# A change to a kernel

A Trainium2 kernel in raw Bass. Each change is traced through the code before it is run; then its result is given, and at the end why.

## The inputs

From the reference program:

~~~python
kernel_name = 'mk_perceiver_d1_seqx_r2_296b6e'
~~~

The reference program's inputs, by name, type and shape:

~~~text
x: float32 [32, 32, 512]
ctx_1024: float32 [32, 257, 512]
mask_BxS2_bf1: bool [32, 257]
L0_xattn_Wq: float32 [512, 512]
L0_xattn_bq: float32 [512]
L0_xattn_Wk: float32 [512, 512]
L0_xattn_bk: float32 [512]
L0_xattn_Wv: float32 [512, 512]
L0_xattn_bv: float32 [512]
L0_xattn_Wo: float32 [512, 512]
L0_xattn_bo: float32 [512]
L0_attn_Wqkv: float32 [1536, 512]
L0_attn_bqkv: float32 [1536]
L0_attn_Wout: float32 [512, 512]
L0_attn_bout: float32 [512]
L0_attn_gamma: float32 [512]
L0_attn_beta: float32 [512]
L0_ffn_gate_w: float32 [64, 512]
L0_ffn_shared_wg: float32 [256, 512]
L0_ffn_shared_wu: float32 [256, 512]
L0_ffn_shared_wd: float32 [512, 256]
L0_ffn_expert_wg: float32 [64, 256, 512]
L0_ffn_expert_wu: float32 [64, 256, 512]
L0_ffn_expert_wd: float32 [64, 512, 256]
~~~

## The kernel

This version passes the check below. Parts that the changes do not touch are left out, as marked.

~~~python
from contextlib import ExitStack
import numpy as np
import concourse.bass as bass
from concourse import mybir
F32 = mybir.dt.float32
F32R = mybir.dt.float32r
I32 = mybir.dt.int32
U32 = mybir.dt.uint32
U8 = mybir.dt.uint8
ALU = mybir.AluOpType
ACT = mybir.ActivationFunctionType
AX = mybir.AxisListType
P = 128
NB, L, D = 32, 32, 512
S = 257
S1 = S - 1
DC = D // P
NH, HD = 16, 32
HG = P // HD
T = NB * L
NT = T // P
BT = P // L
E, K, I, CAP = 64, 8, 256, 512
IC = I // P
SCALE = float(1.0 / np.sqrt(HD))
FILL = float(1e8 * np.sqrt(HD))
OPEN = 3e38
LN_EPS, FEAT_EPS = 1e-5, 1e-4
BLK = 2 * P
JB = T // BLK
NI = E + T * K // BLK
PADTOK = float(T)
C_ID, C_ONE, C_TRI, C_CAU, C_IE, C_P = 0, P, 2 * P, 3 * P, 4 * P, 4 * P + E
C_N = C_P + 1
def constants():
    c = np.zeros((P, C_N), np.float32)
    r = np.arange(P)
    c[:, C_ID:C_ID + P] = np.eye(P)
    c[:, C_ONE:C_ONE + P] = 1
    c[:, C_TRI:C_TRI + P] = r[:, None] < r[None, :]
    c[:, C_CAU:C_CAU + P] = ((r[:, None] // L == r[None, :] // L) & (r[:, None] <= r[None, :])) * np.float32(SCALE)
    c[:, C_IE:C_IE + E] = np.arange(E)
# ... lines 43 to 49 stand in the diff
SHARED_LAST = [("down", 3)]
STEPS = [n for s in sorted(POST) for n in POST[s]]
BANK = {n: i % 2 for i, n in enumerate(STEPS)}
NTH = {n: i // 2 for i, n in enumerate(STEPS)}
PER = [sum(1 for n in STEPS if BANK[n] == b) for b in (0, 1)]
PRE = {4: "norm", 18: "xT", 20: "q"}
BIAS = 2
EARLY = 5
def wait(eng, sem, value, inc=None):
    if type(value) is int:
        if value > 0:
            eng.wait_ge(sem, value)
    else:
        eng.wait_ge(sem, value)
        if inc is not None:
            eng.sem_inc(inc, 1)
def stage_a(nc, d):
    with ExitStack() as ctx:
        def sb(name, shape, dt=F32):
            return ctx.enter_context(nc.sbuf_tensor(name, shape, dt))
        def sem(name):
            return ctx.enter_context(nc.semaphore(name))
        bank = [ctx.enter_context(nc.psum_tensor(f"bank{i}", [P, 512], F32)) for i in range(8)]
        kv_ps, sc_ps, at_ps, av_ps, px = bank[0:2], bank[2:4], bank[4], bank[5], bank[6:8]
        cn = d.cn
        ident, ones, tri = cn[:, C_ID:C_ID + P], cn[:, C_ONE:C_ONE + P], cn[:, C_TRI:C_TRI + P]
        causal, iota_e, pidx = cn[:, C_CAU:C_CAU + P], cn[:, C_IE:C_IE + E], cn[:, C_P:C_P + 1]
        wq = sb("wq", [P, DC, D])
        raw = sb("raw", [P, DC, D])
        wkh, wkl = sb("wkh", [P, DC, D], F32R), sb("wkl", [P, DC, D], F32R)
        wvh, wvl = sb("wvh", [P, DC, D], F32R), sb("wvl", [P, DC, D], F32R)
        wo = sb("wo", [P, DC, D])
        wqkv = sb("wqkv", [P, DC, 3 * D])
        wout = sb("wout", [P, DC, D])
# ... lines 84 to 86 left out
        rowb = sb("rowb", [P, 5, D])
# ... lines 88 to 93 left out
        warm = sb("warm_a", [1, 1])
        kt = d.kt
        vb = [d.vb, sb("vb1", [P, 2, D])]
        nl = [sb(f"nl{i}", [P, DC]) for i in range(2)]
        vlc = sb("vlc", [P, DC, NB])
        qb = [sb(f"qb{i}", [P, DC, P]) for i in range(2)]
        prob = d.prob
        mx, nbias, rs, rr = sb("mx", [P, DC]), sb("nbias", [P, DC]), sb("rs", [P, DC]), sb("rr", [P, DC])
        att = sb("att", [P, 2, D])
        ot = sb("ot", [P, DC, P])
        qt = sb("qt", [P, DC, P])
        xa = sb("xa", [P, D])
        xat = sb("xat", [P, DC, P])
        st, mv = sb("st", [P, 6]), sb("mv", [P, 2])
        vep, rstd, half = sb("vep", [P, 1]), sb("rstd", [P, 1]), sb("half", [P, 1])
        xr, x1, xn = sb("xr", [P, D]), sb("x1", [P, D]), sb("xn", [P, D])
        x1b, x2 = sb("x1b", [P, D]), sb("x2", [P, D])
        y = x1b
        xt = sb("xt", [P, DC, P])
        ott = xt
# ... lines 114 to 123 stand in the diff
        oh = sb("oh", [P, K, E])
        pad = oh[:, :, :].rearrange("p k e -> p (k e)")[:, 0:2 * E].rearrange("p (e w) -> p e w", w=2)
        mask, msum = sb("mask", [P, E]), sb("msum", [P, E])
        tok, ad, a8 = sb("tok", [P, 1]), sb("ad", [P, E]), sb("a8", [P, K])
        idx, entry = d.idx, d.entry
        flat = [a[:, :, :].rearrange("p c s -> p (c s)") for a in (craw[0], craw[1], qb[0], qt, qb[1], xat)]
        sx, sy = [a[:, 0:D] for a in flat[:4]], [a[:, D:2 * D] for a in flat[:2]] + flat[4:]
        sxt = [wq[:, j, :].rearrange("p (c n) -> p c n", c=DC) for j in range(2)]
        sh = [wq[:, 2, j * I:(j + 1) * I] for j in range(2)]
        sht = [wq[:, 3, j * I:(j + 1) * I].rearrange("p (c n) -> p c n", c=IC) for j in range(2)]
        sd_ps = [at_ps, av_ps]
        s_sl = [sem(f"shared_rows_in{j}") for j in range(SHA)]
        s_sT, s_sTc, s_sgu, s_sth, s_sh = (sem(n) for n in ("shared_xT", "shared_xT_copied", "shared_gu", "shared_tanh", "shared_h"))
        s_shT, s_shTc, s_sd, s_sy, s_ss = (sem(n) for n in ("shared_hT", "shared_hT_copied", "shared_down", "shared_added", "shared_stored"))
        s_cn, s_wq, s_wk, s_wv, s_ctl, s_wrest = (sem(n) for n in ("cn_in", "wq_in", "wk_in", "wv_in", "ctl_in", "wrest_in"))
        s_ctx = [sem(f"ctx_in{i}") for i in range(2)]
        s_xa, s_xr = sem("xa_in"), sem("xr_in")
        s_pad, s_padtok, s_pads = sem("pad_set"), sem("pad_tokens_set"), sem("pad_stored")
        s_vlps, s_vlsb, s_nl = sem("vl_projected"), sem("vl_copied"), sem("last_negated")
        s_zero = sem("zeros_set")
# ... lines 144 to 152 left out
        s_px = [sem(f"px_written{i}") for i in range(2)]
        s_xe = [sem(f"px_read{i}") for i in range(2)]
# ... lines 155 to 159 left out
        tick = sem("tick")
# ... lines 161 to 163 left out
        def body(front, prev, t, nxt, per_batch, on_post, on_pre, on_shared=None):
            for b in range(BT):
                for k in range(6):
# ... lines 167 to 170 left out
                    if prev:
                        for n in POST.get(s, ()):
                            on_post(n, t - 1)
                    if on_shared is not None:
                        for n, j in SHARED.get(s, ()):
# ... lines 176 to 183 left out
        def px_wait(eng, n, t, inc=None):
            wait(eng, s_px[BANK[n]], t * PER[BANK[n]] + NTH[n] + 1, inc)
        def xe_wait(eng, n, t, inc=None):
            wait(eng, s_xe[BANK[n]], t * PER[BANK[n]] + NTH[n] + 1, inc)
# ... lines 188 to 193 left out
        def _(sp):
# ... lines 195 to 197 left out
            sp.dma_start(raw[:, :, :], d.wk).then_inc(s_wk, 16)
            def load_ctx(t, b, first=False):
                n = BT * t + b
                par = b % 2
                wait(sp, s_cl, n - 1, tick)
                wait(sp, s_m, n - 1, tick)
# ... lines 204 to 211 left out
            sp.dma_start(raw[:, :, :], d.wv).then_inc(s_wv, 16)
# ... lines 213 to 219 left out
            def per_batch(t, b, k, front, nxt, prev):
# ... lines 221 to 223 left out
                if k == 2 and b == 1 and type(t) is int and t == 0:
                    for dst, src in ((wo, d.wo), (rowb, d.rowb), (wqkv, d.wqkv), (wout, d.wout), (gate, d.gate), (sgu, d.sgu), (sdn, d.sdn)):
                        sp.dma_start(dst[:, :, :], src).then_inc(s_wrest, 16)
            def on_pre(n, t):
                if n == "q":
                    wait(sp, s_pt, t + 1, tick)
# ... lines 230 to 233 left out
            def on_post(n, t):
                if n == "x3T":
                    wait(sp, s_xn, 2 * t + 2, tick)
                    sp.dma_start(d.xn[bass.ds(t * P, P), :], xn[:, :]).then_inc(s_xns, 16)
                    sp.dma_start(d.acc[bass.ds(t * P, P), :], x2[:, :]).then_inc(s_ys, 16)
                if n == "outproj":
                    xe_wait(sp, "oproj", t, tick)
# ... lines 241 to 255 left out
            def load_shared(j, x, y, landed):
                sp.wait_ge(s_xns, 16 * (j + 1))
                sp.wait_ge(s_ys, 16 * (j + 1))
                sp.dma_start(x, d.xn[j * P:(j + 1) * P, :]).then_inc(landed, 16)
# ... lines 260 to 286 left out
        def _(pool):
# ... lines 288 to 292 left out
            def root(n):
                wait(pool, s_var, n + 1, tick)
# ... lines 295 to 301 left out
            def on_post(n, t):
                if n == "oproj":
                    wait(pool, s_wrest, 16 * 7)
                    wait(pool, s_xr, 16 * (t + 1), tick)
                    nc.gpsimd.tensor_tensor(xr[:, :], xr[:, :], rowb[:, 0, :], ALU.add).then_inc(s_xb, 1)
                    root(norm_post(t, 0))
                    xe_wait(pool, "oproj", t, tick)
                    pool.wait_ge(s_blank, 16 * (NT + 1))
                    pool.sem_inc(tick, 1)
# ... lines 311 to 317 left out
                    nc.gpsimd.tensor_tensor(x1b[:, :], x1[:, :], rowb[:, 4, :], ALU.add).then_inc(s_x1b, 1)
                if n == "outproj":
                    root(norm_post(t, 1))
                    root(norm_post(t, 2))
                if n == "pos":
                    wait(pool, s_idx, t + 1, tick)
                    pool.wait_ge(s_pads, 16 * (NT + 1))
                    pool.sem_inc(tick, 1)
# ... lines 326 to 330 left out
        def _(act):
# ... lines 332 to 334 left out
            def high(t, b):
# ... lines 336 to 338 left out
                for c in range(DC):
                    ins = nc.scalar.activation(ch[b % 2][:, c, :], craw[b % 2][:, c, 0:S1], ACT.Identity, bias=nl[b % 2][:, c:c + 1])
                ins.then_inc(s_ch, 1)
            def q_blocks(t, b):
# ... lines 343 to 345 left out
                for i in range(HG):
                    r = slice(i * HD, (i + 1) * HD)
                    last = nc.scalar.copy(qb[b % 2][r, :, i * HD:(i + 1) * HD], qt[r, :, b * L:(b + 1) * L])
                last.then_inc(s_qb, 1)
            act.wait_ge(s_pt, 1)
            nc.scalar.copy(xat[:, :, :], sc_ps[0][:, :].rearrange("p (c n) -> p c n", c=DC)).then_inc(s_pte, 1)
# ... lines 352 to 359 left out
            def per_batch(t, b, k, front, nxt, prev):
# ... lines 361 to 377 left out
                if k == 4 and carried:
                    for j in range(2):
                        wait(act, s_tr, 2 * (n - 1) + j + 1)
                        nc.scalar.copy(att[:, j, :], at_ps[:, :]).then_inc(s_at, 1)
                if k == 5 and front:
                    values(n, b, k)
                if k == 5 and front and b == 3 and nxt:
                    q_blocks(t + 1, 0)
            def values(n, b, k):
                wait(act, s_kv, 6 * n + k + 1)
                wait(act, s_av, n - 1)
                nc.scalar.copy(vb[b % 2][:, k - 4, :], kv_ps[k % 2][:, :]).then_inc(s_ve, 1)
            def on_pre(n, t):
                if n == "xT":
                    wait(act, s_pt, t + 1)
                    wait(act, s_pq, t)
                    nc.scalar.copy(xat[:, :, :], sc_ps[0][:, :].rearrange("p (c n) -> p c n", c=DC)).then_inc(s_pte, 1)
            def on_post(n, t):
                out = px[BANK[n]] if n in BANK else None
                done = s_xe[BANK[n]]
# ... lines 398 to 406 stand in the diff
                    nc.scalar.activation(mn[:, j, :], mn[:, j, :], ACT.Exp).then_inc(s_e, 1)
                if n == "router":
                    wait(act, s_v8, t + 1)
                    nc.scalar.activation(e8[:, :], v8[:, :], ACT.Exp, scale=-1.0).then_inc(s_e8, 1)
            def on_shared(n, j):
                k = j % 2
                if n == "xT":
                    act.wait_ge(s_sT, j + 1)
                    nc.scalar.copy(sxt[k], sc_ps[k][:, :].rearrange("p (c n) -> p c n", c=DC)).then_inc(s_sTc, 1)
                if n == "gu":
                    act.wait_ge(s_sgu, j + 1)
                    nc.scalar.activation(sh[k], kv_ps[k][:, 0:I], ACT.Tanh, scale=0.5).then_inc(s_sth, 1)
                if n == "hT":
                    act.wait_ge(s_shT, j + 1)
                    nc.scalar.copy(sht[k], sc_ps[k][:, 0:I].rearrange("p (c n) -> p c n", c=IC)).then_inc(s_shTc, 1)
            passes(act, per_batch, on_post, on_pre, on_shared)
        @block.vector
        def _(dve):
# ... lines 425 to 431 stand in the diff
                dve.drain()
                V.bn_stats(st[:, :], src[:, :])
                dve.drain()
                V.bn_aggr(mv[:, :], st[:, :])
                dve.drain()
                V.tensor_scalar(vep[:, :], mv[:, 1:2], LN_EPS, None, ALU.add).then_inc(s_var, 1)
                wait(dve, s_rstd, count + 1)
                ins = V.tensor_scalar(dst[:, :], src[:, :], mv[:, 0:1], rstd[:, 0:1], ALU.subtract, ALU.mult)
                if ready is not None:
                    ins.then_inc(ready, 1)
            def low(t, b):
                n = BT * t + b
                wait(dve, s_ch, n + 1)
                for c in range(DC):
                    ins = V.scalar_tensor_tensor(cl[b % 2][:, c, :], craw[b % 2][:, c, 0:S1], nl[b % 2][:, c:c + 1], ch[b % 2][:, c, :].bitcast(F32),
                                                 ALU.add, ALU.subtract)
                ins.then_inc(s_cl, 1)
            def negate_last(t, b):
                wait(dve, s_ctx[b % 2], 32 * (2 * t + b // 2 + 1))
                V.tensor_scalar(nl[b % 2][:, :], craw[b % 2][:, :, S1], -1.0, None, ALU.mult).then_inc(s_nl, 1)
            def masks(t, b):
                n = BT * t + b
                wait(dve, s_ctx[b % 2], 32 * (2 * t + b // 2 + 1))
                V.tensor_scalar(cap[b % 2][:, :], mu8[b % 2][:, :], OPEN, -FILL, ALU.mult, ALU.add).then_inc(s_m, 1)
            def pre_q(t):
                wait(dve, s_pq, t + 1)
                V.tensor_tensor(qt[:, :, :], sc_ps[1][:, :].rearrange("p (c n) -> p c n", c=DC),
                                colb[:, 0, :].unsqueeze(2).to_broadcast([P, DC, P]), ALU.add).then_inc(s_pqe, 1)
# ... lines 460 to 463 left out
            V.tensor_scalar(pad[:, :, 0], pidx.to_broadcast([P, E]), PADTOK, None, ALU.add).then_inc(s_padtok, 1)
# ... lines 465 to 467 left out
            V.tensor_copy(wkh[:, :, :], raw[:, :, :])
            dve.drain()
            V.tensor_tensor(wkl[:, :, :], raw[:, :, :], wkh[:, :, :].bitcast(F32), ALU.subtract).then_inc(s_wkd, 1)
# ... lines 471 to 475 left out
            V.tensor_copy(wvh[:, :, :], raw[:, :, :])
            dve.drain()
            V.tensor_tensor(wvl[:, :, :], raw[:, :, :], wvh[:, :, :].bitcast(F32), ALU.subtract).then_inc(s_wvd, 1)
            negate_last(0, 1)
            pre_q(0)
            def scaled(t, b):
# ... lines 482 to 484 left out
                V.reciprocal(rr[:, :], rs[:, :])
                dve.drain()
                for g in range(DC):
                    ins = V.tensor_scalar(pr[:, g, :], pr[:, g, :], rr[:, g:g + 1], None, ALU.mult)
                ins.then_inc(s_pn, 1)
            def attended(t, b):
                n = BT * t + b - 1
                pb = (b - 1) % 4
                wait(dve, s_av, n + 1)
                if pb == 0:
                    t0 = t - 1 if b == 0 else t
                    wait(dve, s_px[BANK["oproj"]], (t0 - 1) * PER[BANK["oproj"]] + NTH["oproj"] + 1)
                for i in range(HG):
                    r = slice(i * HD, (i + 1) * HD)
                    ins = V.tensor_tensor(ot[r, :, pb * L:(pb + 1) * L],
                                          av_ps[r, :].rearrange("p (c n) -> p c n", c=DC)[:, :, i * HD:(i + 1) * HD],
                                          vlc[r, :, bass.ds(n, 1)].to_broadcast([HD, DC, L]), ALU.add)
                ins.then_inc(s_od, 1)
            def per_batch(t, b, k, front, nxt, prev):
                n = BT * t + b
                carried = (front or b == 0) and (b > 0 or prev)
                if k == 0 and front and (b < 3 or nxt):
                    masks(t, b + 1) if b < 3 else masks(t + 1, 0)
                if k == 2 and carried:
                    scaled(t, b)
                if k == 3 and b == 1 and type(t) is int and t == 0:
# ... lines 511 to 518 stand in the diff
                    if nxt or b < 2:
                        negate_last(t, b + 2) if b < 2 else negate_last(t + 1, b - 2)
                if k == 5 and carried:
                    attended(t, b)
                if k >= 4 and front:
                    for g in (2 * (k - 4), 2 * (k - 4) + 1):
                        wait(dve, s_sc, 4 * n + g + 1)
                        if g == 0:
                            wait(dve, s_tr, 2 * (n - 1))
                        V.tensor_tensor(prob[b % 2][:, g, :], sc_ps[g % 2][:, 0:S], cap[b % 2][:, :], ALU.min).then_inc(s_sa, 1)
                if k == 5 and front:
                    dve.drain()
                    V.tensor_reduce(mx[:, :], prob[b % 2][:, :, :], AX.X, ALU.max)
                    dve.drain()
                    V.tensor_scalar(nbias[:, :], mx[:, :], -SCALE, None, ALU.mult).then_inc(s_nb, 1)
            def on_pre(n, t):
                if n == "norm":
                    wait(dve, s_xa, 16 * (t + 1), tick)
                    norm(xa, xa, norm_pre(t), s_pre)
                if n == "q":
                    wait(dve, s_qb, 4 * t)
                    pre_q(t)
            def on_post(n, t):
                out, done = px[BANK[n]], s_xe[BANK[n]]
                if n == "oproj":
                    px_wait(dve, n, t)
                    wait(dve, s_xb, t + 1)
                    wait(dve, s_x1b, t)
                    V.tensor_tensor(x1[:, :], out[:, :], xr[:, :], ALU.add).then_inc(done, 1)
                    wait(dve, s_xns, 16 * t, tick)
                    norm(x1, xn, norm_post(t, 0), s_xn)
                if n in ("q", "k"):
                    j = "qk".index(n)
                    px_wait(dve, n, t)
                    V.tensor_tensor(mxx[:, j, :].rearrange("p (c n) -> p c n", c=DC), out[:, :].rearrange("p (c n) -> p c n", c=DC),
                                    colb[:, 3 + j, :].unsqueeze(2).to_broadcast([P, DC, P]), ALU.add).then_inc(done, 1)
                    dve.drain()
                    V.tensor_scalar(mn[:, j, :], mxx[:, j, :], 0.0, None, ALU.min).then_inc(s_mn, 1)
                    dve.drain()
                    V.tensor_scalar(mxx[:, j, :], mxx[:, j, :], 0.0, None, ALU.max)
                if n == "v":
# ... lines 560 to 589 stand in the diff
                    of = xn[:, :]
                    norm(xn, xn, norm_post(t, 1), None)
                    dve.drain()
                    V.tensor_tensor(of, of, rowb[:, 3, :], ALU.mult)
                    dve.drain()
                    wait(dve, s_x1b, t + 1)
                    V.tensor_tensor(x2[:, :], of, x1b[:, :], ALU.add)
                    norm(x2, xn, norm_post(t, 2), s_xn)
                if n == "router":
                    px_wait(dve, n, t)
                    V.tensor_copy(lg[:, :], out[:, 0:E]).then_inc(done, 1)
                    dve.drain()
                    V.max(v8[:, :], lg[:, :]).then_inc(s_v8, 1)
                    dve.drain()
                    V.max_index(i8[:, :], v8[:, :], lg[:, :])
                    dve.drain()
                    wait(dve, s_scat, 16 * K * t)
                    V.tensor_copy(f8[:, :], i8[:, :])
                    V.tensor_copy(entry[:, :, 0], tok[:, :].to_broadcast([P, K]))
                    dve.drain()
                    V.tensor_scalar(tok[:, :], tok[:, :], float(P), None, ALU.add)
                    V.tensor_tensor(oh[:, :, :], iota_e.unsqueeze(1).to_broadcast([P, K, E]), f8[:, :].unsqueeze(2).to_broadcast([P, K, E]), ALU.is_equal)
# ... lines 612 to 616 left out
                    V.reciprocal(w8[:, :], e8[:, :])
# ... lines 618 to 620 left out
                    V.reciprocal(wsum[:, :], wsum[:, :])
                    dve.drain()
                    V.tensor_scalar(entry[:, :, 1], w8[:, :], wsum[:, 0:1], None, ALU.mult)
                if n == "pos":
                    px_wait(dve, n, t)
                    V.scalar_tensor_tensor(ad[:, :], out[:, 0:E], float(E), iota_e, ALU.mult, ALU.add).then_inc(done, 1)
                    V.tensor_tensor(msum[:, :], msum[:, :], mask[:, :], ALU.add)
                    dve.drain()
                    V.tensor_tensor(oh[:, :, :], oh[:, :, :], ad[:, :].unsqueeze(1).to_broadcast([P, K, E]), ALU.mult)
# ... lines 630 to 633 left out
            def on_shared(n, j):
                k = j % 2
                if n == "gu":
                    dve.wait_ge(s_sth, j + 1)
                    V.scalar_tensor_tensor(sh[k], sh[k], 1.0, kv_ps[k][:, 0:I], ALU.add, ALU.mult)
                    dve.drain()
                    V.tensor_tensor(sh[k], kv_ps[k][:, I:2 * I], sh[k], ALU.mult).then_inc(s_sh, 1)
                if n == "down":
                    dve.wait_ge(s_sd, j + 1)
                    V.scalar_tensor_tensor(sy[j], sd_ps[k][:, :], 0.5, sy[j], ALU.mult, ALU.add).then_inc(s_sy, 1)
            dve.wait_ge(s_pads, 16 * (NT + 1))
            passes(dve, per_batch, on_post, on_pre, on_shared)
            dve.wait_ge(s_px[0], NT * PER[0] + 1)
            V.tensor_copy(d.cnt[:, :], px[0][:, 0:E]).then_inc(s_cnt, 1)
# ... lines 648 to 658 left out
            V.tensor_tensor_scan(end[:, :], ones[:, 0:E], a[:, :], 0.0, ALU.mult, ALU.add)
# ... lines 660 to 664 left out
            V.scalar_tensor_tensor(own[:, :], end[:, :], pidx, spare[:, :], ALU.is_gt, ALU.mult)
            dve.drain()
            for f, values in enumerate((iota_e, start[:, :], cnt[:, :], ones[:, 0:E])):
                V.tensor_tensor(picked[:, f, :], values, own[:, :], ALU.mult)
# ... lines 669 to 677 left out
            V.scalar_tensor_tensor(rem, block_nr, float(-BLK), held, ALU.mult, ALU.add)
            V.scalar_tensor_tensor(col[:, 3:4], block_nr, float(2 * E), e, ALU.mult, ALU.add)
            dve.drain()
            V.tensor_tensor(col[:, 3:4], col[:, 3:4], valid, ALU.mult)
            V.scalar_tensor_tensor(col[:, 1:2], rem, float(P), valid, ALU.is_gt, ALU.mult).then_inc(d.s_picked, 1)
        @block.tensor
        def _(pe):
            mm, tr = nc.tensor.matmul, nc.tensor.transpose
            def pre_t(t):
                wait(pe, s_pre, t + 1)
                for c in range(DC):
                    last = tr(sc_ps[0][:, c * P:(c + 1) * P], xa[:, c * P:(c + 1) * P], ident)
                last.then_inc(s_pt, 1)
            def pre_q(t):
                wait(pe, s_pte, t + 1)
                for g in range(DC):
                    for c in range(DC):
                        last = mm(sc_ps[1][:, g * P:(g + 1) * P], wq[:, c, g * P:(g + 1) * P], xat[:, c, :], start=c == 0, stop=c == DC - 1)
# ... lines 696 to 699 left out
            def last_values():
                pe.wait_ge(s_ctl, 16)
                for g in range(DC):
                    for c in range(DC):
                        last = mm(px[0][:, g * NB:(g + 1) * NB], raw[:, c, g * P:(g + 1) * P], ctl[:, c, :], start=c == 0, stop=c == DC - 1)
                last.then_inc(s_vlps, 1)
            def prob_t(n, b, j):
                wait(pe, s_at, 2 * (n - 1) + j)
                for g in range(DC):
                    last = tr(at_ps[:, g * P:(g + 1) * P], prob[(b - 1) % 2][:, g, j * P:(j + 1) * P], ident)
                last.then_inc(s_tr, 1)
            def per_batch(t, b, k, front, nxt, prev):
# ... lines 712 to 717 left out
                if k < 4 and front:
                    wait(pe, s_ve, 2 * n - 1 + k) if k < 2 else wait(pe, s_ke, 4 * n + k - 1)
                    out = kv_ps[k % 2][:, 0:S1]
                    for c in range(DC):
                        w = slice(k * P, (k + 1) * P)
                        mm(out, wkh[:, c, w], h[:, c, :], start=c == 0, stop=False)
                        mm(out, wkh[:, c, w], lo[:, c, :], start=False, stop=False)
                        last = mm(out, wkl[:, c, w], h[:, c, :], start=False, stop=c == DC - 1)
# ... lines 726 to 732 left out
                if k >= 4 and front:
                    wait(pe, s_ke, 4 * n + k - 1)
                    r = slice((k - 4) * P, (k - 3) * P)
                    out = kv_ps[k % 2][:, :]
                    for c in range(DC):
                        mm(out, h[:, c, r], wvh[:, c, :], start=c == 0, stop=False)
                        mm(out, h[:, c, r], wvl[:, c, :], start=False, stop=False)
                        last = mm(out, lo[:, c, r], wvh[:, c, :], start=False, stop=c == DC - 1)
# ... lines 741 to 746 left out
                if k == 5 and carried:
# ... lines 748 to 751 left out
                    for g in range(DC):
                        w = slice(g * P, (g + 1) * P)
                        mm(av_ps[:, w], vb[pb][:, 0, w], att[:, 0, w], start=True, stop=False)
                        last = mm(av_ps[:, w], vb[pb][:, 1, w], att[:, 1, w], start=False, stop=True)
                    last.then_inc(s_av, 1)
                if k >= 4 and front:
                    if k == 4:
                        wait(pe, s_qb, n + 1)
                    for g in (2 * (k - 4), 2 * (k - 4) + 1):
# ... lines 761 to 766 left out
                        mm(sc_ps[g % 2][:, 0:S], qb[b % 2][:, g, :], kt[:, g, :], start=True, stop=True).then_inc(s_sc, 1)
                if k == 4 and carried and front:
                    prob_t(n, b, 1)
                if k == 5 and b == 0 and type(t) is int and t == 0:
                    last_values()
            def on_pre(n, t):
                if n == "xT":
                    wait(pe, s_sa, 4 * (BT * (t - 1) + 3))
                    pre_t(t)
                if n == "q":
                    pre_q(t)
            def on_post(n, t):
                bk = BANK[n]
                out = px[bk]
                if n == "oproj":
                    wait(pe, s_od, BT * (t + 1))
                    pe.wait_ge(s_wrest, 16 * 7)
                if n == "x1T":
                    wait(pe, s_xn, 2 * t + 1)
                if n in ("q", "x3T"):
                    wait(pe, s_xe[BANK["x1T"]], t * PER[BANK["x1T"]] + NTH["x1T"] + 1)
                if n == "x3T":
# ... lines 789 to 803 stand in the diff
                    wait(pe, s_mask, t + 1)
                wait(pe, s_xe[bk], t * PER[bk] + NTH[n])
                if n == "oproj":
                    for c in range(DC):
                        last = mm(out[:, :], ot[:, c, :], wo[:, c, :], start=c == 0, stop=c == DC - 1)
                elif n in ("x1T", "x3T"):
                    for c in range(DC):
                        last = tr(out[:, c * P:(c + 1) * P], xn[:, c * P:(c + 1) * P], ident)
                elif n in ("q", "k"):
                    off = "qk".index(n) * D
                    for g in range(DC):
                        for c in range(DC):
                            last = mm(out[:, g * P:(g + 1) * P], wqkv[:, c, off + g * P:off + (g + 1) * P], xt[:, c, :],
                                      start=c == 0, stop=c == DC - 1)
                elif n == "v":
# ... lines 819 to 834 stand in the diff
                elif n == "router":
                    for c in range(DC):
                        last = mm(out[:, 0:E], xt[:, c, :], gate[:, c, :], start=c == 0, stop=c == DC - 1)
                elif n == "pos":
                    mm(out[:, 0:E], tri, mask[:, :], start=True, stop=False)
                    last = mm(out[:, 0:E], ones, msum[:, :], start=False, stop=True)
                last.then_inc(s_px[bk], 1)
            def on_shared(n, j):
                k = j % 2
                if n == "xT":
                    pe.wait_ge(s_sl[j], 32)
                    if j < 2:
                        pe.wait_ge(s_sa, 4 * NB)
                    else:
                        pe.wait_ge(s_shTc, j - 1)
                    for c in range(DC):
                        last = tr(sc_ps[k][:, c * P:(c + 1) * P], sx[j][:, c * P:(c + 1) * P], ident)
                    last.then_inc(s_sT, 1)
                if n == "gu":
                    if j < 2:
# ... lines 855 to 858 left out
                    for c in range(DC):
                        last = mm(kv_ps[k][:, :], sxt[k][:, c, :], sgu[:, c, :], start=c == 0, stop=c == DC - 1)
                    last.then_inc(s_sgu, 1)
                if n == "hT":
                    pe.wait_ge(s_sh, j + 1)
                    for c in range(IC):
                        last = tr(sc_ps[k][:, c * P:(c + 1) * P], sh[k][:, c * P:(c + 1) * P], ident)
                    last.then_inc(s_shT, 1)
                if n == "down":
# ... lines 868 to 872 left out
                    for c in range(IC):
                        last = mm(sd_ps[k][:, :], sht[k][:, c, :], sdn[:, c, :], start=c == 0, stop=c == IC - 1)
# ... lines 875 to 877 left out
            pe.wait_ge(s_xe[0], NT * PER[0])
            mm(px[0][:, 0:E], ones, msum[:, :], start=True, stop=True).then_inc(s_px[0], 1)
# ... lines 880 to 885 left out
class Tile:
    def __init__(self, nc, ctx, half, own):
        def sb(name, shape, dt=F32):
            return ctx.enter_context(nc.sbuf_tensor(f"{name}{half}", shape, dt))
# ... lines 890 to 892 left out
        self.xg = [sb(f"xg{i}_", [P, D]) for i in range(NX)]
        self.ys = [sb(f"ys{i}_", [P, D])[:, :] for i in range(NY - SHA)] + own
# ... lines 895 to 901 left out
def stage_b(nc, d):
    with ExitStack() as ctx:
        def sb(name, shape, dt=F32):
            return ctx.enter_context(nc.sbuf_tensor(name, shape, dt))
# ... lines 906 to 908 left out
        ident, ones = cn[:, C_ID:C_ID + P], cn[:, C_ONE:C_ONE + P]
        iota_e, pidx = cn[:, C_IE:C_IE + E], cn[:, C_P:C_P + 1]
        tiles = [Tile(nc, ctx, h, own) for h, own in enumerate((d.sx, d.sy))]
        bank = [ctx.enter_context(nc.psum_tensor(f"ebank{i}", [P, 512], F32)) for i in range(8)]
        xt_ps, gu_ps, ht_ps, y_ps = bank[0:2], bank[2:4], bank[4:6], bank[6:8]
        wgu, wd = ([sb(f"w{n}{i}", [P, a, D]) for i in range(NW - 1)] + [last] for n, a, last in (("gu", DC, d.sgu_in), ("d", IC, d.sdn_in)))
# ... lines 915 to 939 left out
        tick = sem("tick_b")
# ... lines 941 to 983 left out
        def done(eng, tile, name, item, behind=0):
# ... lines 985 to 987 left out
        def before(eng, name, item):
            eng.wait_ge(tiles[0].s[name], item.i + BIAS)
            eng.sem_inc(tick, 1)
            eng.wait_ge(tiles[1].s[name], item.cb + BIAS)
            eng.sem_inc(tick, 1)
        @block.sync
        def _(sp):
# ... lines 995 to 1003 left out
            for s, by in biased:
                sp.sem_inc(s, by)
            sp.wait_ge(d.s_scat, 16 * K * NT)
            for j, r in enumerate((slice(0, 2), slice(2, NR))):
# ... lines 1008 to 1016 left out
            def part_of(it, part):
                its = items(sp, it, part, 8)
                es = experts(sp, etab[0:1, bass.ds(it * U + (part + 3), 5)])
                for k in range(part, part + 4):
                    with sp.If(its[k + 3].valid):
                        before(sp, "down", its[k])
                        load_d((k + 3) % NW, es[k - part])
                    with sp.If(its[k + NW].valid):
                        w_done(sp, "gu_low", its[k])
                        sp.sem_inc(tick, 1)
# ... lines 1027 to 1030 left out
        def _(pool):
            def gather_ready(item):
                pool.wait_ge(s_ig, item.i + 1)
                if type(item.i) is not int:
                    pool.sem_inc(tick, 1)
            def gather(item, tile):
                nc.gpsimd.indirect_dma_start(tile.xg[item.q][:, :], None, d.xn,
                                             bass.IndirectOffsetOnAxis(ig[item.q][:, tile.half:tile.half + 1], 0),
                                             bounds_check=T - 1, oob_is_err=False).then_inc(tile.s_g[item.q], 16)
            def scatter(item, tile):
                done(pool, tile, "y_ready", item)
                pool.sem_inc(tick, 1)
                if tile.half == 0:
                    pool.wait_ge(s_ia, item.i + 1)
                    pool.sem_inc(tick, 1)
                    pool.wait_ge(s_added[item.par], ((U // 2) * item.it + item.k // 2 + item.cbq + 1) * 16)
                    pool.sem_inc(s_go, 1)
# ... lines 1048 to 1060 left out
            def part_of(it, part):
                its = items(pool, it, part - 1, 5, TAB3)
                its.update(items(pool, it, part + AHEAD, 4))
                for k in range(part, part + 4):
                    with pool.If(its[k + AHEAD].valid):
                        before(pool, "xT", its[k - 1])
# ... lines 1067 to 1073 left out
            pool.sem_inc(tick, 1)
            pool.wait_ge(s_added[1], ((of1 & (P - 1)) + (odd[3] & (P - 1)) + 1) * 16)
            pool.sem_inc(tick, 1)
# ... lines 1077 to 1080 left out
        def _(act):
            def h_turned(item, tile):
                done(act, tile, "hT", item)
                nc.scalar.copy(tile.ht[:, :, :], ht_ps[tile.half][:, 0:IC * P].rearrange("p (c n) -> p c n", c=IC)).then_inc(tile.s["hT_copied"], 1)
            def silu(item, tile):
                done(act, tile, "gu", item)
                nc.scalar.activation(tile.sg[:, :], gu_ps[tile.half][:, 0:I], ACT.Silu).then_inc(tile.s["silu"], 1)
            def turned(item, tile):
                done(act, tile, "xT", item)
                nc.scalar.copy(tile.xth[item.par][:, :, :], xt_ps[tile.half][:, :].rearrange("p (c n) -> p c n", c=DC)).then_inc(tile.s["xT_high"], 1)
            def high_gu(w, par, turn):
                act.wait_ge(s_wgu[w], (turn + 1) * 16)
                nc.scalar.copy(guh[par][:, :, :], wgu[w][:, :, :]).then_inc(s_w["gu_high"], 1)
            def weigh(item, tile):
                act.wait_ge(s_go, item.i + (BIAS + 3))
                done(act, tile, "down", item)
                act.sem_inc(tick, 1)
                nc.scalar.activation(tile.ys[item.q][:, :], y_ps[tile.half][:, :], ACT.Copy,
                                     scale=tg[:, :, :, :].rearrange("p r e w -> p (r e) w")[:, bass.ds(item.col(tile.half), 1), 1]).then_inc(tile.s["y_ready"], 1)
            def shared_xt(j):
                act.wait_ge(s_sT, j + 1)
                nc.scalar.copy(sxt[j], xt_ps[j % 2][:, :].rearrange("p (c n) -> p c n", c=DC)).then_inc(s_sTc, 1)
# ... lines 1103 to 1107 left out
            def shared_ht(j):
# ... lines 1109 to 1111 left out
                nc.scalar.copy(tiles[j % 2].ht[:, :, :], xt_ps[j % 2][:, 0:I].rearrange("p (c n) -> p c n", c=IC)).then_inc(s_shTc, 1)
            def blank(xg):
                nc.scalar.activation(xg[:, :], cn[:, 0:D], ACT.Copy, scale=0.0).then_inc(s_blank, 1)
# ... lines 1115 to 1154 left out
        def _(dve):
            V = nc.vector
            def hidden(item, tile):
                done(dve, tile, "silu", item)
                V.tensor_tensor(tile.h[:, :], gu_ps[tile.half][:, I:2 * I], tile.sg[:, :], ALU.mult).then_inc(tile.s["h_ready"], 1)
# ... lines 1160 to 1162 left out
            def low_x(item, tile):
                done(dve, tile, "xT_high", item)
# ... lines 1165 to 1169 left out
            def gather_rows(item):
                for h, c in enumerate(columns(src, item)):
                    ins = V.tensor_copy(ig[item.q][:, h:h + 1], c)
                ins.then_inc(s_ig, 1)
            def scatter_rows(item):
                dve.wait_ge(s_go, item.i + (BIAS + 3))
                dve.sem_inc(tick, 1)
                for h, c in enumerate(columns(dst, item)):
                    ins = V.tensor_copy(ia[item.q][:, h:h + 1], c)
                ins.then_inc(s_ia, 1)
# ... lines 1180 to 1189 left out
            V.tensor_tensor_scan(run[0:1, 0, :], ones[0:1, :], two, 0.0, ALU.mult, ALU.add)
            for q in range(NX):
                w = slice(q, P, NX)
                V.tensor_tensor_scan(run[0:1, 1, w], ones[0:1, 0:P // NX], two[:, w], 0.0, ALU.mult, ALU.add)
            for q in range(2):
                w = slice(q, P, 2)
                V.tensor_tensor_scan(run[0:1, 2, w], ones[0:1, 0:P // 2], two[:, w], 0.0, ALU.mult, ALU.add)
# ... lines 1197 to 1199 left out
            V.tensor_tensor(row[0:1, 4:7, :], run[0:1, :, :], two.unsqueeze(1).to_broadcast([1, 3, P]), ALU.subtract)
# ... lines 1201 to 1207 left out
            def shared_h(j):
# ... lines 1209 to 1211 left out
                V.tensor_tensor(tiles[j % 2].h[:, :], sgu_ps[j][:, I:2 * I], tiles[j % 2].sg[:, :], ALU.mult).then_inc(s_sh, 1)
# ... lines 1213 to 1230 left out
            V.tensor_copy(src[:, CAP // P:NR, :], bank[7][:, 0:E].unsqueeze(1).to_broadcast([P, NR - CAP // P, E])).then_inc(s_spread, 1)
# ... lines 1232 to 1254 left out
        def _(pe):
            mm, tr = nc.tensor.matmul, nc.tensor.transpose
            def split_mm(out, ah, al, bh, bl, c, n):
                mm(out, ah[:, c, :], bh[:, c, :], start=c == 0, stop=False)
                mm(out, ah[:, c, :], bl[:, c, :], start=False, stop=False)
                return mm(out, al[:, c, :], bh[:, c, :], start=False, stop=c == n - 1)
            def turn_x(item, tile):
                pe.wait_ge(tile.s_g[item.q], ((item.turn if tile.half == 0 else item.cbq) + 1) * 16)
                done(pe, tile, "xT_low", item, 1)
                for c in range(DC):
                    last = tr(xt_ps[tile.half][:, c * P:(c + 1) * P], tile.xg[item.q][:, c * P:(c + 1) * P], ident)
                last.then_inc(tile.s["xT"], 1)
            def turn_h(item, tile):
                done(pe, tile, "h_ready", item)
                for c in range(IC):
                    last = tr(ht_ps[tile.half][:, c * P:(c + 1) * P], tile.h[:, c * P:(c + 1) * P], ident)
                last.then_inc(tile.s["hT"], 1)
            def gate_up(item, tile):
                w_done(pe, "gu_low", item)
                done(pe, tile, "h_ready", item, 1)
                done(pe, tile, "xT_low", item)
# ... lines 1276 to 1278 left out
            def down(item, tile):
                pe.wait_ge(s_wd[item.w], (item.wturn + 1) * 16)
                done(pe, tile, "y_ready", item, 1)
                done(pe, tile, "hT_copied", item)
                for c in range(IC):
                    last = mm(y_ps[tile.half][:, :], tile.ht[:, c, :], wd[item.w][:, c, :], start=c == 0, stop=c == IC - 1)
                last.then_inc(tile.s["down"], 1)
            def shared_turn(j):
                if j >= 2:
                    pe.wait_ge(s_sTc, j - 1)
                for c in range(DC):
                    last = tr(xt_ps[j % 2][:, c * P:(c + 1) * P], sx[j][:, c * P:(c + 1) * P], ident)
                last.then_inc(s_sT, 1)
            def shared_gu(j):
                pe.wait_ge(s_sTc, j + 1)
                for c in range(DC):
                    last = mm(sgu_ps[j][:, :], sxt[j][:, c, :], sgu[:, c, :], start=c == 0, stop=c == DC - 1)
                last.then_inc(s_sgu, 1)
            def shared_turn_h(j):
# ... lines 1298 to 1301 left out
                for c in range(IC):
                    last = tr(xt_ps[j % 2][:, c * P:(c + 1) * P], tiles[j % 2].h[:, c * P:(c + 1) * P], ident)
                last.then_inc(s_shT, 1)
            def shared_down(j):
# ... lines 1306 to 1310 left out
                for c in range(IC):
                    last = mm(sd_ps[j % 2][:, :], tiles[j % 2].ht[:, c, :], sdn[:, c, :], start=c == 0, stop=c == IC - 1)
                last.then_inc(s_sd, 1)
            pe.wait_ge(d.s_picked, 1)
            for f in range(4):
                last = mm(bank[7][0:1, f * E:(f + 1) * E], col[:, f:f + 1], ident[:, 0:E], start=True, stop=True)
# ... lines 1317 to 1329 left out
            mm(bank[7][:, 0:E], ident[:, P - 1:P].to_broadcast([P, P]), tg[:, CAP // P - 1, :, 0], start=True, stop=True).then_inc(s_last, 1)
# ... lines 1331 to 1352 left out
def build(nc, d):
    d.xn = nc.dram_tensor("xn_rows", (T, D), F32, kind="Internal").ap()
    d.table = nc.dram_tensor("slot_table", (T, E, 2), F32, kind="Internal").ap()
    d.acc1 = nc.dram_tensor("second_sums", (T + P, D), F32, kind="Internal").ap()
    d.slots = d.table.rearrange("s e w -> (s e) w")
    with ExitStack() as ctx:
        d.cn = ctx.enter_context(nc.sbuf_tensor("cn", [P, C_N], F32))
# ... lines 1360 to 1368 left out
        d.sdn_in = ctx.enter_context(nc.sbuf_tensor("sdn", [P, IC, D], F32))
        d.kt = ctx.enter_context(nc.sbuf_tensor("kt", [P, DC, S], F32))
        d.vb = ctx.enter_context(nc.sbuf_tensor("vb0", [P, 2, D], F32))
        d.prob = [ctx.enter_context(nc.sbuf_tensor(f"prob{i}", [P, DC, S], F32)) for i in range(2)]
        flat = [a[:, :, :].rearrange("p c s -> p (c s)") for a in (d.kt, d.vb, *d.prob)]
        d.sx, d.sy = [a[:, 0:D] for a in flat], [a[:, D:2 * D] for a in flat]
# ... lines 1375 to 1380 left out
def kernel(**inputs):
# ... lines 1382 to 1389 left out
    qkvb = v["L0_attn_bqkv"].reshape(3, D)
# ... lines 1391 to 1393 left out
    arrays = {
# ... lines 1395 to 1406 left out
        "edn": v[pre + "expert_wd"].reshape(E, D, IC, P).transpose(0, 3, 2, 1),
        "colb": np.stack([cols(v["L0_xattn_bq"]), cols(v["L0_xattn_bk"]), cols(v["L0_xattn_bv"]), cols(qkvb[0]), cols(qkvb[1])], axis=1),
        "rowb": np.concatenate([v["L0_xattn_bo"], qkvb[2], v["L0_attn_bout"], v["L0_attn_gamma"], v["L0_attn_beta"]]),
# ... lines 1410 to 1417 left out
    d.rowb = d.rowb.partition_broadcast(P).rearrange("p (r n) -> p r n", r=5)
    d.acc = nc.dram_tensor("out_rows", (T + P, D), F32, kind="ExternalOutput").ap()
    build(nc, d)
    r = run(nc, [feeds], core_ids=[0])
    return r.results[0]["out_rows"][:T].reshape(NB, L, D)
~~~

## The check

Each version is built for the chip and then run in the instruction-level simulator with its race detector on. The run must end, and the outputs must be finite and agree with the reference within bounds. A version can fail by a data race, a semaphore race, a deadlock, NaN or inf, wrong values, a read of memory that it has not written, or a refusal by the build. The simulator fills memory that was never written with NaN and refuses most reads of bytes that still belong to an earlier tile.

## Change 1, to the kernel above

~~~diff
--- before.py
+++ after.py
@@ -43,7 +43,7 @@
     c[:, C_P] = r
     return c
 POST = {6: ["oproj"], 9: ["x1T"], 10: ["q", "k"], 11: ["v"], 14: ["A0", "A1"], 15: ["A2", "A3"], 16: ["OUTa"], 17: ["OUTb"],
-        18: ["oT"], 19: ["outproj"], 22: ["x3T", "router"], 23: ["pos"]}
+        19: ["outproj"], 22: ["x3T", "router"], 23: ["pos"]}
 SHA = 4
 SHARED = {0: [("xT", 0), ("xT", 1)], 2: [("gu", 0)], 4: [("hT", 0)], 5: [("down", 0)], 6: [("gu", 1)], 9: [("xT", 2)], 11: [("hT", 1), ("down", 1)],
           17: [("xT", 3)], 19: [("gu", 2), ("gu", 3)], 22: [("hT", 2), ("hT", 3)], 23: [("down", 2)]}
@@ -114,10 +114,9 @@
         am = sb("am", [P, DC, D])
         mn, mxx = am[:, 0:2, :], am[:, 2:4, :]
         kp = x2[:, :].rearrange("p (c n) -> p c n", c=DC)
-        qz = raw[:, :, :].rearrange("p c (i n) -> p c i n", i=HG)
-        ve = sb("ve", [P, NH, HD + 1])
-        rd = sb("rd", [P, 2, NH // 2])
-        o = xn[:, :].rearrange("p (h e) -> p h e", h=NH)
+        qp = raw[:, 0, :].rearrange("p (c n) -> p c n", c=DC)
+        ve = sb("ve", [P, D])
+        rd = xn
         lg = sb("lg", [P, E])
         v8, i8, f8 = sb("v8", [P, K]), sb("i8", [P, K], U32), sb("f8", [P, K])
         e8, w8, wsum = sb("e8", [P, K]), sb("w8", [P, K]), sb("wsum", [P, 1])
@@ -398,9 +397,6 @@
                 if n in ("x1T", "x3T"):
                     px_wait(act, n, t)
                     nc.scalar.copy(xt[:, :, :], out[:, :].rearrange("p (c n) -> p c n", c=DC)).then_inc(done, 1)
-                if n == "oT":
-                    px_wait(act, n, t)
-                    nc.scalar.copy(ott[:, :, :], out[:, :].rearrange("p (c n) -> p c n", c=DC)).then_inc(done, 1)
                 if n in ("q", "k"):
                     j = "qk".index(n)
                     wait(act, s_mn, 2 * t + j + 1)
@@ -425,7 +421,6 @@
             V = nc.vector
             V.memset(y[:, :], 0.0).then_inc(s_zero, 1)
             V.memset(msum[:, :], 0.0)
-            V.memset(ve[:, :, HD:HD + 1], 1.0)
             dve.drain()
             V.memset(rs[:, :], 0.0).then_inc(s_zero, 1)
             def norm(src, dst, count, ready):
@@ -511,8 +506,6 @@
                     dve.wait_ge(s_vlps, 1)
                     V.tensor_tensor(vlc[:, :, :], px[0][:, 0:DC * NB].rearrange("p (c n) -> p c n", c=DC),
                                     colb[:, 2, :].unsqueeze(2).to_broadcast([P, DC, NB]), ALU.add).then_inc(s_vlsb, 1)
-                    V.memset(qz[:, :, :, :], 0.0)
-                    dve.drain()
                 if k == 4 and front:
                     if b < 3 or nxt:
                         low(t, b + 1) if b < 3 else low(t + 1, 0)
@@ -560,30 +553,26 @@
                     dve.drain()
                     wait(dve, s_e, 2 * (t + 1))
                     wait(dve, s_ys, 16 * t)
-                    for i in range(HG):
-                        r = slice(i * HD, (i + 1) * HD)
-                        V.scalar_tensor_tensor(qz[r, :, i, :], mn[r, 0, :].rearrange("p (c n) -> p c n", c=DC), FEAT_EPS,
-                                               mxx[r, 0, :].rearrange("p (c n) -> p c n", c=DC), ALU.add, ALU.add)
+                    V.scalar_tensor_tensor(qp[:, :, :], mn[:, 0, :].rearrange("p (c n) -> p c n", c=DC), FEAT_EPS,
+                                           mxx[:, 0, :].rearrange("p (c n) -> p c n", c=DC), ALU.add, ALU.add)
                     V.scalar_tensor_tensor(kp[:, :, :], mn[:, 1, :].rearrange("p (c n) -> p c n", c=DC), FEAT_EPS,
                                            mxx[:, 1, :].rearrange("p (c n) -> p c n", c=DC), ALU.add, ALU.add).then_inc(s_phi, 1)
                     px_wait(dve, n, t)
-                    V.tensor_tensor(ve[:, :, 0:HD], out[:, :].rearrange("p (h e) -> p h e", h=NH),
-                                    rowb[:, 1, :].rearrange("p (h e) -> p h e", h=NH), ALU.add).then_inc(done, 1)
+                    V.tensor_tensor(ve[:, :], out[:, :], rowb[:, 1, :], ALU.add).then_inc(done, 1)
                 if n[0] == "A":
                     g = int(n[1])
                     px_wait(dve, n, t)
                     V.tensor_tensor(am[:, g, :].rearrange("p (i n) -> p i n", i=HG), out[:, :].rearrange("p (i n) -> p i n", i=HG),
                                     causal.unsqueeze(1).to_broadcast([P, HG, P]), ALU.mult).then_inc(done, 1)
-                if n[:3] == "OUT":
-                    j = "ab".index(n[3])
-                    hv = out[:, 0:8 * (HD + 1)].rearrange("p (h e) -> p h e", h=8)
+                if n == "OUTa":
                     px_wait(dve, n, t)
-                    V.tensor_scalar(rd[:, j, :], hv[:, :, HD], FEAT_EPS, None, ALU.add)
-                    dve.drain()
-                    V.reciprocal(rd[:, j, :], rd[:, j, :])
-                    dve.drain()
-                    V.tensor_tensor(o[:, 8 * j:8 * j + 8, :], hv[:, :, 0:HD], rd[:, j, :].unsqueeze(2).to_broadcast([P, 8, HD]),
-                                    ALU.mult).then_inc(done, 1)
+                    V.tensor_scalar(rd[:, :], out[:, :], FEAT_EPS, None, ALU.add).then_inc(done, 1)
+                    dve.drain()
+                    V.reciprocal(rd[:, :], rd[:, :])
+                    dve.drain()
+                if n == "OUTb":
+                    px_wait(dve, n, t)
+                    V.tensor_tensor(ott[:, :, :].rearrange("p c n -> p (c n)"), out[:, :], rd[:, :], ALU.mult).then_inc(done, 1)
                 if n == "outproj":
                     px_wait(dve, n, t)
                     V.tensor_tensor(xn[:, :], out[:, :], rowb[:, 2, :], ALU.add).then_inc(done, 1)
@@ -789,15 +778,14 @@
                     wait(pe, s_xn, 2 * t + 2)
                 if n == "A0":
                     wait(pe, s_phi, t + 1)
+                if n in ("A1", "A3"):
+                    return
                 if n == "OUTa":
                     for g in range(DC):
                         m = f"A{g}"
                         wait(pe, s_xe[BANK[m]], t * PER[BANK[m]] + NTH[m] + 1)
                     wait(pe, s_xe[BANK["v"]], t * PER[BANK["v"]] + NTH["v"] + 1)
-                if n == "oT":
-                    for m in ("OUTa", "OUTb"):
-                        wait(pe, s_xe[BANK[m]], t * PER[BANK[m]] + NTH[m] + 1)
-                before = {"outproj": "oT", "router": "x3T"}.get(n)
+                before = {"outproj": "OUTb", "router": "x3T"}.get(n)
                 if before:
                     wait(pe, s_xe[BANK[before]], t * PER[BANK[before]] + NTH[before] + 1)
                 if n == "pos":
@@ -819,16 +807,25 @@
                     for c in range(DC):
                         last = mm(out[:, :], xt[:, c, :], wqkv[:, c, 2 * D:3 * D], start=c == 0, stop=c == DC - 1)
                 elif n[0] == "A":
-                    g = int(n[1])
-                    last = mm(out[:, :], kp[:, g, :], qz[:, g, :, :].rearrange("p i n -> p (i n)"), start=True, stop=True)
+                    i0 = int(n[1])
+                    second = f"A{i0 + 1}"
+                    wait(pe, s_xe[BANK[second]], t * PER[BANK[second]] + NTH[second])
+                    pe.sem_inc(tick, 1)
+                    for g in range(DC):
+                        for i in (i0, i0 + 1):
+                            r = slice(i * HD, (i + 1) * HD)
+                            ins = mm(px[BANK[f"A{i}"]][:, g * P:(g + 1) * P], kp[r, g, :], qp[r, g, :], start=True, stop=True)
+                            if g == DC - 1:
+                                ins.then_inc(s_px[BANK[f"A{i}"]], 1)
+                    return
                 elif n[:3] == "OUT":
-                    for i in range(8):
-                        h = 8 * "ab".index(n[3]) + i
-                        last = mm(out[:, i * (HD + 1):(i + 1) * (HD + 1)], am[:, h // HG, (h % HG) * P:(h % HG + 1) * P], ve[:, h, :],
-                                  start=True, stop=True)
-                elif n == "oT":
-                    for c in range(DC):
-                        last = tr(out[:, c * P:(c + 1) * P], xn[:, c * P:(c + 1) * P], ident)
+                    pe.sem_inc(tick, 1)
+                    for g in range(DC):
+                        for i in range(HG):
+                            w = slice(g * P, (g + 1) * P)
+                            h = g * HG + i
+                            last = mm(out[i * HD:(i + 1) * HD, w], ones[:, 0:HD] if n == "OUTa" else ve[:, h * HD:(h + 1) * HD], am[:, i, w],
+                                      start=True, stop=True)
                 elif n == "outproj":
                     for c in range(DC):
                         last = mm(out[:, :], ott[:, c, :], wout[:, c, :], start=c == 0, stop=c == DC - 1)
~~~

### Trace

1. Hunks in order.
- `POST` loses `"oT"`, so `STEPS`, `BANK`, `NTH` and `PER` move.
- `qz`, the 3-D `ve` and the small `rd` become `qp = raw[:, 0, :]`, `ve` [P, D] and `rd = xn`. `o` goes.
- ACT loses its `oT` copy into `ott`.
- DVE loses the memset of the ones column of `ve`.
- DVE loses the memset of `qz` and the `dve.drain()` after it.
- DVE `v` writes `qp` and `ve` whole. `OUTa` writes `rd`. `OUTb` writes `ott`.
- PE returns for A1 and A3, and `before` names `OUTb`.
- PE A steps issue 32-row matmuls into two banks. OUT steps issue 32-column matmuls. Both add `tick` increments.

2. New tables. `STEPS` has 15 names.
- Bank 0: oproj 0, q 1, v 2, A1 3, A3 4, OUTb 5, x3T 6, pos 7.
- Bank 1: x1T 0, k 1, A0 2, A2 3, OUTa 4, outproj 5, router 6.
- `PER` = [8, 7]. The tail uses `NT * PER[0]` = 64 on bank 0, and DVE waits for `s_px[0]` at 65; both derive from the table. No printed line still indexes "oT".

3. Do the counts hold where A1 and A3 return early? At t=0, A0 waits for `s_phi` 1, `s_xe[1]` 2 (x1T, k) and, through `second`, `s_xe[0]` 3 (oproj, q, v). It then raises `s_px[1]` to 3 and `s_px[0]` to 4. DVE waits for exactly 3 for A0 and 4 for A1. A2 waits for `s_xe[1]` 3 and `s_xe[0]` 4, meaning A0 and A1 are evacuated. At t=3, A0 waits for 23 and 27, and at t=7 for 51 and 59. Each is `t*PER + NTH`, with nothing skipped.

4. Can ACT and DVE increments of one `s_xe` swap? ACT's x1T increment on bank 1 needs PE's x1T, which waits for `s_xe[1]` at 7t, all earlier evacuations. ACT's x3T on bank 0 needs PE's wait for 8t+6. The DVE pos increment follows PE's wait for 8t+7. Every count has one possible source.

5. PSUM and row tiles. The Trainium skill (PSUM) forbids two row tiles in one bank × quadrant at once. A0 (rows 0-31) goes to bank 1 and A1 (rows 32-63) to bank 0. For A2/A3, rows 64-95 reach bank 1 and 96-127 bank 0 only after the waits of step 3. All four g-matmuls of one bank use the same row tile. Each has `start=True, stop=True`, so cleared bits lose no partial sum. `ins.then_inc` sits on each bank's last matmul, and matmuls complete in program order. When A0's bank is read, the remaining A1 write is in the other bank.

6. Are the 32-wide operands legal? `kp[r, g, :]` and `qp[r, g, :]` both start at 0, 32, 64 or 96, with K=32, M=128, N=128. OUT writes `out[i * HD:(i + 1) * HD, w]` at partition 32i with M=32, K=128. The skill's TensorE page names these starts for row and column tiles and lets different column tiles share a bank. How the builder derives a tile position is not printed, so a small risk stays.

7. Values. Feature g*128 + i*32 + e belongs to head 4g+i, and the A block in the bank of `A{i}`, columns g*P, is that head's key × query. DVE stores it in `am[:, i, w]` with `causal`, scale included as before. OUTb gives partition i*32+e, column (g, query), from `ve[:, h * HD:(h + 1) * HD]` with h = g*HG+i. That is already the layout of `ott[:, c, :]`. OUTa sums the same scaled scores with ones, so every partition of a head holds its denominator; FEAT_EPS is then added. The product equals the old quotient, and the transpose is not needed.

8. `rd = xn`: who still reads xn? PE's x1T transposes precede OUTa in PE order, and DVE waits for OUTa's `s_px[1]`. The store of the previous xn is covered by `wait(dve, s_xns, 16 * t, tick)` before the norm. The add and the reciprocal are separated by a drain, and the reciprocal and OUTb by another. Outproj overwrites xn only after `s_px`, which follows PE's wait for OUTb's `done`.

9. `ott = xt` is now written by DVE. Readers q, k and v are older PE work than OUTb. ACT's x1T write was awaited by PE q. Outproj waits for `s_xe[0]` at 8t+6, which is OUTb's increment. ACT's x3T write follows PE x3T, itself after outproj and after that wait. Both write orders close.

10. `qp` in raw: the last reader of wv is `last_values`, awaited by `dve.wait_ge(s_vlps, 1)` long before the first v. The next tile's `qp` write comes after DVE's wait for q, behind the previous A matmuls on PE. `kp` carries `s_phi` and follows `qp` on the same in-order queue. All of `qp` and `ve` is written, so the memsets have no remaining user. `ve` is protected by v's `done`, which OUTa awaits.

11. The removed drain also stood after the `vlc` write at t=0, b=1, k=3. `attended(0, 1)` reads `vlc` on DVE at k=5. Between them k=4 issues `low(0, 2)` (four instructions), `negate_last(0, 3)` and two `prob` minima, with no drain. `attended` waits for `s_av` 1; its `s_px` wait has value -7 and vanishes. Is there a path from `s_vlsb` back to DVE? Its waiter is not printed; PE's lines before the av matmuls are left out. The skill's VectorE page says a stale same-engine read is removed by one intervening DVE op, and here at least seven stand between. On the chip it is safe; a strict detector wanting a semaphore or drain could object. This stays open.

12. Added `tick` increments: no printed line waits on `tick`, so they satisfy nothing wrongly. Space: `ve` shrinks from 528 to 512 floats and `rd` loses 16, so nothing grows.

13. Weighing. Counts, banks, layout and aliases close. The riskiest new access is the pair of row tiles into both px banks, closed by `wait(pe, s_xe[BANK[second]], ...)` beside the ordinary bank wait. The remaining doubt is `vlc` without its drain, which would appear as a data race, and after it the builder's view of partition 96. The forecast is a pass, with the race as the main alternative.

Verdict before the run: it passes the check (chance of passing: 66 in 100).

### Result

The version failed with a data race.

~~~text
RaceCondition: Single-core race (core 0)
READ(vlc) without proper synchronization with prior op WRITE(vlc) which is DVE instruction #46, but this READ is only synchronized with DVE instructions through #45.
Prior Instruction I-1481 : DVE TensorTensor wait:S[vl_projected]>=1 out=[dt.float32@vlc_set:[[128, 128], [1, 128]]] in=[dt.float32@bank6_set:[[512, 128], [1, 128]], dt.float32@colb_set+8:[[20, 128], [1, 4], [0, 32]]] op=AluOpType.add  update:S[vl_copied]++1
Current Instruction I-1494 : DVE TensorTensor wait:S[av_done]>=1 out=[dt.float32@ot_set:[[512, 32], [128, 4], [1, 32]]] in=[dt.float32@bank5_set:[[512, 32], [128, 4], [1, 32]], dt.float32@vlc_set:[[128, 32], [32, 4], [0, 32]]] op=AluOpType.add 
~~~

## Trying a fix

Step 11 found it. DVE instruction #46 is the `vlc` write that raises `vl_copied`; the read in `attended` is ordered only through #45, since its `av_done` wait brings back nothing later. The deleted `dve.drain()` closed that gap, so only it returns, without the `qz` memset.

~~~diff
--- before.py
+++ after.py
@@ -507,4 +507,5 @@
                     V.tensor_tensor(vlc[:, :, :], px[0][:, 0:DC * NB].rearrange("p (c n) -> p c n", c=DC),
                                     colb[:, 2, :].unsqueeze(2).to_broadcast([P, DC, NB]), ALU.add).then_inc(s_vlsb, 1)
+                    dve.drain()
                 if k == 4 and front:
                     if b < 3 or nxt:
~~~

The drain makes DVE finish the `vlc` write before any later DVE instruction, so `attended` is ordered behind it, as in the passing kernel. It changes no semaphore count and takes no space. The risk is a fault that the early stop hid: the 32-row matmuls at partition 96, the new `rd = xn` and `ott` writes, or `qp` in `raw`. Steps 3, 8, 9 and 10 close the counts and aliases, so a pass is likelier. Chance of passing: 77 in 100.

The patched version passed the check.

The run confirms that this race was the only fault the check meets, though the patched version was not run on a chip. The one `dve.drain()` cures it by real order on DVE. It stands in the branch for t=0, b=1, k=3, and it keeps all of the change's new layout. No other printed place needs mending.

## Why change 1 failed

The rule is the checker's, read from the message and from the pass of the patched version: a DVE read of bytes that an earlier DVE instruction wrote needs a drain or a wait that reaches the writer. Before the change, the drain behind the `qz` memset covered `vlc` too. The Trainium skill's VectorE page says one intervening DVE op removed the measured stale read; seven stand here, so by that measurement only the checker objects.

The trace in hindsight. Step 11 found the exact pair. It wrote that "a strict detector wanting a semaphore or drain could object" and left it open. Step 13 went wrong in the weighing, where it still forecast a pass. The seven intervening instructions were counted correctly, but they answer for the chip, not for a check run with a race detector on.

The printed code leaned towards the fault. It puts `dve.drain()` between dependent DVE instructions, as in `norm`, and no printed line waits on `s_vlsb` to bring the write back to DVE.

The pass of the patched version bears out the weighing of the counts and aliases in steps 3, 8 and 9.

To carry over. When a change removes a `dve.drain()`, alone or together with the instruction it stood behind, list every earlier DVE write that the drain covered, and find for each later DVE reader another drain or a wait that reaches the write. Intervening DVE ops may protect the chip, but this race detector does not count them.
